# A change to a kernel

A Trainium2 kernel in raw Bass. Each change is traced through the code before it is run; then its result is given, and at the end why.

## The inputs

From the reference program:

~~~python
kernel_name = 'mk_decoder_preln_d2_seqx_r4_00baa5'
~~~

The reference program's inputs, by name, type and shape:

~~~text
x: float32 [2, 1024, 256]
ctx_768: float32 [2, 154, 192]
L0_attn_w_q: float32 [16, 16]
L0_attn_b_q: float32 [16, 16]
L0_attn_phi_q: float32 [16, 16]
L0_attn_w_k: float32 [16, 16]
L0_attn_b_k: float32 [16, 16]
L0_attn_phi_k: float32 [16, 16]
L0_attn_w_v: float32 [16, 16]
L0_attn_b_v: float32 [16, 16]
L0_attn_w_out: float32 [256]
L0_attn_b_out: float32 [256]
L0_xattn_ln1_g: float32 [256]
L0_xattn_ln1_b: float32 [256]
L0_xattn_ln2_g: float32 [192]
L0_xattn_ln2_b: float32 [192]
L0_xattn_Wq: float32 [256, 256]
L0_xattn_bq: float32 [256]
L0_xattn_Wk: float32 [192, 256]
L0_xattn_bk: float32 [256]
L0_xattn_Wv: float32 [192, 256]
L0_xattn_bv: float32 [256]
L0_xattn_Wo: float32 [256, 256]
L0_xattn_bo: float32 [256]
L0_ffn_gate_weight: float32 [8, 256]
L0_ffn_e_score_correction_bias: float32 [8]
L0_ffn_gate_proj: float32 [8, 128, 256]
L0_ffn_up_proj: float32 [8, 128, 256]
L0_ffn_down_proj: float32 [8, 256, 128]
L1_attn_q_w: float32 [256, 256]
L1_attn_q_b: float32 [256]
L1_attn_k_w: float32 [256, 256]
L1_attn_k_b: float32 [256]
L1_attn_v_w: float32 [256, 512]
L1_attn_v_b: float32 [512]
L1_attn_g_w: float32 [256, 512]
L1_attn_g_b: float32 [512]
L1_attn_o_w: float32 [512, 256]
L1_attn_o_b: float32 [256]
L1_xattn_Wq: float32 [256, 512]
L1_xattn_Wk: float32 [192, 512]
L1_xattn_Wv: float32 [192, 512]
L1_xattn_Wo: float32 [512, 256]
L1_xattn_bo: float32 [256]
L1_ffn_k0: bool [512, 1024]
L1_ffn_k1: bool [1024, 1024]
L1_ffn_k2: bool [1024, 256]
L1_ffn_s0: float32 []
L1_ffn_s1: float32 []
L1_ffn_s2: float32 []
~~~

## The kernel

This version passes the check below. Parts that the changes do not touch are left out, as marked.

~~~python
from contextlib import ExitStack
import itertools
import math
import numpy as np
import concourse.bass as bass
from concourse import mybir
from concourse.alu_op_type import AluOpType as ALU
ACT = mybir.ActivationFunctionType
F32 = mybir.dt.float32
F16 = mybir.dt.float16
BF16 = mybir.dt.bfloat16
U8 = mybir.dt.uint8
U32 = mybir.dt.uint32
AX_X = mybir.AxisListType.X
P = 128
B, S, D = 2, 1024, 256
NT = B * S // P
# ... lines 18 to 43 left out
        self.eng, self.sem, self.base, self.seen = eng, sem, 0, 0
# ... lines 45 to 51 left out
        self.before = self.base + self.seen
# ... lines 53 to 56 left out
def wait(eng, sem, n):
    if not (isinstance(n, int) and n <= 0):
        eng.wait_ge(sem, n)
QUADS, SLOTS, EXPS = 8, 9, 12
RING = 24
ROOT2 = math.sqrt(2.0)
QUADS, SLOTS, EXPS = 8, 9, 12
RING = 24
ROOT2 = math.sqrt(2.0)
QUADS, SLOTS, EXPS = 8, 9, 12
RING = 24
ROOT2 = math.sqrt(2.0)
PER_RADIAN = TABLE / (2 * math.pi)
QUADS, SLOTS, EXPS = 8, 9, 12
RING = 24
ROOT2 = math.sqrt(2.0)
PER_RADIAN = TABLE / (2 * math.pi)
QUADS, SLOTS, EXPS = 8, 9, 12
RING = 24
ROOT2 = math.sqrt(2.0)
PER_RADIAN = TABLE / (2 * math.pi)
def table_attention(nc, x, ins, early):
    with ExitStack() as ctx:
        sb = lambda n, s, d=F32: ctx.enter_context(nc.sbuf_tensor(f"t_{n}", s, d))
        signals = ctx.enter_context(Signals(nc))
        sem = lambda n: signals.new(f"t_{n}")
        ps = lambda n, s, d=F32: ctx.enter_context(nc.psum_tensor(f"t_{n}", s, d))
        ident = sb("ident", [P, P])
# ... lines 85 to 93 left out
        pT = sb("pT", [P, RING, 512])
# ... lines 95 to 129 left out
        GROUPS = QUADS // 2
# ... lines 131 to 217 left out
        def _(v):
# ... lines 219 to 226 left out
            def variances(b):
# ... lines 228 to 230 left out
                s0, s1, s2, s3 = (sm[:, k, tiles] for k in range(4))
# ... lines 232 to 235 left out
                v.scalar_tensor_tensor(s3, s1, 1.0 / D, s0, ALU.mult, ALU.add).then_inc(var_ready, 1)
# ... lines 237 to 243 left out
            def normalise(t0, t1, done):
                for t in range(t0, t1):
                    v.tensor_scalar(xn[:, t], x[:, t, :], sm[:, 2, t:t + 1], sm[:, 4, t:t + 1],
                                    ALU.subtract, ALU.mult).then_inc(done, 1)
# ... lines 248 to 328 left out
            def copy_o(g, j):
                v.wait_ge(weighed, SLOTS * g + LAST_SLOT[j] + 1)
# ... lines 331 to 346 left out
            def pre_o(n):
                t0, tiles, c0, wide = place_of(n)
# ... lines 349 to 356 left out
            def post_o(n):
                t0, tiles, c0, wide = place_of(n)
# ... lines 359 to 455 left out
        def _(a):
# ... lines 457 to 493 left out
            def copy_o(g, j):
                a.wait_ge(weighed, SLOTS * g + LAST_SLOT[j] + 1)
                if g:
                    a.wait_ge(ot_turned, 2 * (g - 1) + j + 1)
                a.copy(oT[:, j, :], ot[j][:]).then_inc(ot_copied, 1)
# ... lines 499 to 507 left out
            for h in range(2):
# ... lines 509 to 514 left out
                for c, (w, parts) in enumerate(((cosines, cos_parts), (sines, sin_parts))):
                    a.wait_ge(formed, 2 * h + 1 + c)
                    a.copy(parts[:, :, 0, 512 * h:512 * h + 512], piece(w)).then_inc(rounded, 1)
# ... lines 518 to 634 left out
CTX, CK = 154, 192
# ... lines 636 to 639 left out
class Rows:
    RING = 4
    def __init__(self, nc, ctx, signals, name, x, room):
        sb = lambda n, s, d=F32: ctx.enter_context(nc.sbuf_tensor(f"{name}_{n}", s, d))
        sem = lambda n: signals.new(f"{name}_{n}")
# ... lines 645 to 696 left out
    def high(self, a, n):
        if n % 2 == 0:
            a.wait_ge(self.nm_ready, n // 2 + 1)
        for t in (2 * n, 2 * n + 1):
            wait(a, self.turned, t - self.RING + 1)
            a.activation(self.xh[:, t % self.RING, 0, :], self.x[:, t, :], ACT.Identity, bias=self.sm[:, 0, t:t + 1], scale=self.sm[:, 3, t:t + 1]).then_inc(self.xh_ready, 1)
    def low(self, v, own, n):
# ... lines 704 to 706 left out
        for t in (2 * n, 2 * n + 1):
            v.wait_ge(own.sem, own.base + own.seen - 1 + t % 2)
            v.wait_ge(self.xh_ready, t + 1)
            wait(v, self.turned, t - self.RING + 1)
            v.tensor_tensor(self.xh[:, t % self.RING, 1, :], self.xn[:, t % 2, :], self.xh[:, t % self.RING, 0, :], ALU.subtract).then_inc(self.xn_ready, 1)
# ... lines 712 to 717 left out
    def copy(self, a, t, d):
        a.wait_ge(self.turned, t + 1)
        a.copy(self.tile(t), d.rearrange("p (c k) -> p c k", c=4)).then_inc(self.xT_ready, 1)
QSCALE = (512 // 8) ** -0.5 / WGAIN
class Opening:
    SPANS, FIRST = ((0, 4), (4, 10), (10, NT)), 2
    def __init__(self, signals, x, room):
        sem = lambda n: signals.new(f"op_{n}")
# ... lines 726 to 729 left out
        self.ident = room[:, 1280:1280 + P]
        self.qT = room[:, 1408:2432].rearrange("p (t c k) -> p t c k", t=2, c=4)
# ... lines 732 to 762 left out
    def normalise(self, a, t):
        a.wait_ge(self.nm_ready, 1 + sum(t >= n for n, _ in self.SPANS[1:]))
        wait(a, self.x_turned, t - 1)
        a.activation(self.xn[:, t % 2, :], self.x[:, t, :], ACT.Identity, bias=self.sm[:, 0, t:t + 1], scale=self.sm[:, 3, t:t + 1]).then_inc(self.normed, 1)
# ... lines 767 to 774 left out
    def high(self, a, t, ps):
        a.wait_ge(self.x_turned, t + 1)
        a.copy(self.xT[:, t % 2, 0:2, :], ps[:, 0:D].rearrange("p (c k) -> p c k", c=2)).then_inc(self.x_high, 1)
# ... lines 778 to 780 left out
    def project(self, t_, t, keys, psq):
        if t >= self.FIRST:
            t_.wait_ge(self.q_copied, t)
        t_.wait_ge(self.x_split, t + 1)
        for ec in range(4):
            for c in range(2):
                for px, pw in ((0, 0), (0, 1), (1, 0)):
                    last = t_.matmul(psq[:, P * ec:P * ec + P], keys.wq16[:, pw, c, P * ec:P * ec + P], self.xT[:, t % 2, 2 * px + c, :],
                                     start=(ec + c + px + pw == 0), stop=(c + px == 2), skip_group_check=True)
        last.then_inc(self.q_ready, 1)
    def copy_q(self, a, t, psq):
        a.wait_ge(self.q_ready, t + 1)
        a.mul(self.qT[:, t % 2].rearrange("p c k -> p (c k)"), psq[:], QSCALE).then_inc(self.q_copied, 1)
class Early:
    def __init__(self, nc, ctx, signals):
        sb = lambda n, s, d=F32: ctx.enter_context(nc.sbuf_tensor(f"ce_{n}", s, d))
# ... lines 797 to 822 left out
class Keys:
    NH, SLOTS = 8, 10
# ... lines 825 to 829 left out
        sb = lambda n, s, d=F32: ctx.enter_context(nc.sbuf_tensor(f"ck_{n}", s, d))
        sem = lambda n: signals.new(f"ck_{n}")
        self.kT = sb("kT", [P, 4, B * CTX])
# ... lines 833 to 852 left out
        self.ident = ahead.ident
        self.cT, self.ps = cT, psum
# ... lines 855 to 902 left out
        ps = self.ps[:, i % 2, :]
# ... lines 904 to 920 left out
    def step_high(self, a, i):
        kind, c = self.STEPS[i]
        a.wait_ge(self.prod, i + 1)
        if kind == "k":
            a.mul(self.kT[:, c, :], self.ps[:, i % 2, 0:B * CTX], 1.0 / WGAIN).then_inc(self.k_used, 1)
# ... lines 926 to 934 left out
    def step_product(self, t_, i):
        mm = t_.matmul
        kind, c = self.STEPS[i]
        ps = self.ps[:, i % 2, :]
# ... lines 939 to 971 left out
def single_attention(nc, x, ins, lent, keys, ahead, early, routes):
    SCALE = E1 ** -0.5
    PAIRS, RINGS = NT // 2, 4
    SPANS = ((0, 4), (4, 10), (10, NT))
    CHUNKS = ((0, P), (P, P), (2 * P, B * CTX - 2 * P))
    LO = Keys.LO_ROW
    THREE = ((0, 0), (0, 1), (1, 0))
    with ExitStack() as ctx:
        sb = lambda n, s, d=F32: ctx.enter_context(nc.sbuf_tensor(f"c0_{n}", s, d))
        signals = ctx.enter_context(Signals(nc))
        sem = lambda n: signals.new(f"c0_{n}")
        ps = lambda n, s, d=F32: ctx.enter_context(nc.psum_tensor(f"c0_{n}", s, d))
# ... lines 984 to 998 left out
        mx, rec = sb("mx", [P, 2, 2]), sb("rec", [P, 2, 2, 2])
        pn = sb("pn", [P, 2, 2, 2, P])
        pT = sb("pT", [P, 2, 2, 4, P], F16)
# ... lines 1002 to 1004 left out
        psx, pss, pst, pso, extra = ps("psx", [P, 512]), ps("pss", [P, 2, 512]), ps("pst", [P, 512]), ps("pso", [P, 512]), ps("extra", [P, 512])
        keys.borrow(ahead, early.cT, ps("keys", [P, 2, 512]))
        ident = keys.ident
# ... lines 1008 to 1018 left out
        scored, max_ready, exp_done, rec_ready, p_turned, p_high, p_split = (
            sem(n) for n in ("scored", "max_ready", "exp_done", "rec_ready", "p_turned", "p_high", "p_split"))
        out_ready, x_done = sem("out_ready"), sem("x_done")
# ... lines 1022 to 1030 left out
        A_BANK = [pst[:, 0:B * CTX], pso[:, 0:B * CTX]]
        VO_BANK = extra[:]
        def inside(p):
            return 0 <= p < PAIRS
        def two(a):
            return a.rearrange("p (b k) -> p b k", b=B)
        def tokens(k):
            c0, n = CHUNKS[k]
            return (pss[0:n, 0, 0:CK], extra[0:n, 0:CK], pss[0:n, 1, 0:CK])[k], n
        def back(c):
            return pst[:, 0:B * CTX] if c == 0 else pso[0:CK - P, 0:B * CTX]
# ... lines 1042 to 1056 left out
        def _(g):
# ... lines 1058 to 1073 left out
            g.memset(pn[:, :, :, 1, :], 0.0).then_inc(made, 1)
# ... lines 1075 to 1087 left out
        def _(v):
# ... lines 1089 to 1129 left out
            def x_low(p):
                if inside(p):
                    v.wait_ge(x_high, p + 1)
                    v.tensor_tensor(xT[:, p % RINGS, 2:4, :], psx[:].rearrange("p (c k) -> p c k", c=2), xT[:, p % RINGS, 0:2, :], ALU.subtract).then_inc(x_split, 1)
            def maxima(p):
                if inside(p):
                    v.wait_ge(scored, p + 1)
                    wait(v, exp_done, p - 1)
                    v.tensor_reduce(mx[:, p % 2, :], two(pss[:, p % 2, 0:2 * CTX]), AX_X, ALU.max, negate=True).then_inc(max_ready, 1)
            def shares(p):
                if inside(p):
                    q = p % 2
                    v.wait_ge(exp_done, p + 1)
                    wait(v, x_done, p - 1)
                    L(v.tensor_scalar(rec[:, q, 0], pn[:, q, :, 1, REST], XSCALE, None, ALU.mult))
                    v.reciprocal(rec[:, q, 1], rec[:, q, 0]).then_inc(rec_ready, 1)
            def p_low(p):
                if inside(p):
                    q = p % 2
                    v.wait_ge(p_high, p + 1)
                    v.tensor_tensor(pT[:, q, 1].rearrange("p s k -> p (s k)"), pst[:], pT[:, q, 0].rearrange("p s k -> p (s k)"), ALU.subtract).then_inc(p_split, 1)
            def add(p):
                if inside(p):
                    v.wait_ge(out_ready, p + 1)
                    v.wait_ge(rec_ready, p + 1)
                    for i in range(2):
                        t = 2 * p + i
                        last = v.scalar_tensor_tensor(x[:, t, :], pso[:, D * i:D * i + D], rec[:, p % 2, 1, i:i + 1], x[:, t, :], ALU.mult, ALU.add)
                    last.then_inc(x_done, 1)
            def woven(s):
                if s in WEIGH_OUT:
                    vo_low(WEIGH_OUT.index(s))
# ... lines 1162 to 1189 left out
            x_low(0)
# ... lines 1191 to 1204 left out
            v.scalar_tensor_tensor(row[r], extra[r, 0:B * CTX], SCALE, row_high[r], ALU.mult, ALU.subtract).then_inc(row_ready, 1)
            offsets(1)
            x_low(1)
            keys.low_of(v, 2)
            keys.low_of(v, 3)
            for s in STEPS:
# ... lines 1211 to 1213 left out
                p_low(s - 1)
                maxima(s + 1)
                if s >= 0:
                    x_low(s + 2)
# ... lines 1218 to 1243 left out
        def _(a):
# ... lines 1245 to 1247 left out
            def normalise(p):
                if inside(p):
                    a.wait_ge(nm_ready, 1 + sum(2 * p >= t0 for t0, _ in SPANS[1:]))
                    wait(a, x_turned, p - 1)
                    for t in (2 * p, 2 * p + 1):
                        a.activation(xn[:, t % 4, :], x[:, t, :], ACT.Identity, bias=sm[:, 0, t:t + 1], scale=sm[:, 3, t:t + 1]).then_inc(normed, 1)
            def high_x(p):
                if inside(p):
                    a.wait_ge(x_turned, p + 1)
                    wait(a, scored, p - RINGS + 1)
                    a.copy(xT[:, p % RINGS, 0:2, :], psx[:].rearrange("p (c k) -> p c k", c=2)).then_inc(x_high, 1)
# ... lines 1259 to 1264 left out
            def exps(p):
                if inside(p):
                    q = p % 2
                    a.wait_ge(max_ready, p + 1)
                    a.wait_ge(made, 6)
                    wait(a, p_turned, p - 1)
                    wait(a, rec_ready, p - 1)
                    for i in range(2):
                        flat = pn[:, q, i].rearrange("p s k -> p (s k)")
                        last = a.activation(flat[:, 0:CTX], pss[:, q, CTX * i:CTX * i + CTX], ACT.Exp, bias=mx[:, q, i:i + 1], scale=1.0, accum_out=flat[:, CTX:CTX + 1])
                    last.then_inc(exp_done, 1)
            def high_p(p):
                if inside(p):
                    a.wait_ge(p_turned, p + 1)
                    wait(a, out_ready, p - 1)
                    a.copy(pT[:, p % 2, 0].rearrange("p s k -> p (s k)"), pst[:]).then_inc(p_high, 1)
            def woven(s):
                if s in WEIGH_OUT:
                    b = WEIGH_OUT.index(s)
# ... lines 1284 to 1290 left out
            normalise(0)
# ... lines 1292 to 1296 left out
            normalise(1)
# ... lines 1298 to 1305 left out
            a.copy(c16[:, 0, 0, :], full[:, 0, :]).then_inc(c_high, 1)
# ... lines 1307 to 1319 left out
            a.mul(row_high[r], extra[r, 0:B * CTX], SCALE).then_inc(row_hi, 1)
            a.mul(row[0:1], extra[0:1, 0:B * CTX], SCALE).then_inc(row_hi, 1)
            high_x(1)
            normalise(2)
# ... lines 1324 to 1326 left out
            for s in STEPS:
                woven(s)
                exps(s + 1)
# ... lines 1330 to 1332 left out
                high_p(s)
                high_x(s + 3)
                normalise(s + 4)
# ... lines 1336 to 1346 left out
                if s in (7, 8):
                    for t in (2 * s - 14, 2 * s - 13):
                        routes.copy(a, t, TURNED[t % 2])
# ... lines 1350 to 1352 left out
        def _(t_):
            mm = t_.matmul
            def parted(d, pairs):
                todo = [(l[:, pl], r[:, pr]) for l, r in pairs for pl, pr in THREE]
                for n, (l, r) in enumerate(todo):
                    last = mm(d, l, r, start=(n == 0), stop=(n == len(todo) - 1))
                return last
            def turn_x(p):
                if inside(p):
                    t_.wait_ge(normed, 2 * p + 2)
                    wait(t_, x_split, p)
                    for c in range(2):
                        for i in range(2):
                            last = t_.transpose(psx[:, 2 * P * c + P * i:2 * P * c + P * i + P], xn[:, (2 * p + i) % 4, P * c:P * c + P], ident[:])
                    last.then_inc(x_turned, 1)
            def project(n):
                w = wk16 if n < 2 else wv16
                c = n % 2
                if n == 0:
                    t_.wait_ge(c_split, 2)
                    t_.wait_ge(in_split, 4)
                    t_.wait_ge(c_mid, 1)
                    t_.wait_ge(c_ends, 2)
                if n >= 2:
                    t_.wait_ge(in_split, 4)
                    t_.wait_ge(a_split, n - 1)
                parted(KV_BANK[n], [(w[0:r, :, ch, P * c:P * c + P], c16[0:r, :, ch, :]) for ch, r in ((0, P), (1, CK - P))]).then_inc(kv_made, 1)
            def score(p):
                if inside(p):
                    b, q, r = p // (PAIRS // B), p % 2, p % RINGS
                    t_.wait_ge(x_split, p + 1)
                    wait(t_, exp_done, p - 1)
                    for i in range(2):
                        d = pss[:, q, CTX * i:CTX * i + CTX]
                        for c in range(2):
                            for px, pw in THREE:
                                mm(d, xT[:, r, 2 * px + c, P * i:P * i + P], A[:, pw, c, b, :], start=(i + c + px + pw == 0), stop=False, skip_group_check=True)
                        last = mm(d, one16[:], row[:, CTX * b:CTX * b + CTX], start=False, stop=True, skip_group_check=True)
                    last.then_inc(scored, 1)
            def turn_p(p):
                if inside(p):
                    t_.wait_ge(exp_done, p + 1)
                    wait(t_, p_split, p)
                    if p == 0:
                        t_.wait_ge(kv_split, 3)
                    for k in range(4):
                        last = t_.transpose(pst[:, P * k:P * k + P], pn[:, p % 2, k // 2, k % 2, :], ident[:])
                    last.then_inc(p_turned, 1)
            def output(p):
                if inside(p):
                    b, q = p // (PAIRS // B), p % 2
                    t_.wait_ge(p_split, p + 1)
# ... lines 1405 to 1407 left out
                    for i in range(2):
                        for k in range(2):
                            for pa, pw in THREE:
                                last = mm(pso[:, D * i:D * i + D], pT[:, q, pa, 2 * i + k, :], VO[:, pw, b, k, :],
                                          start=(i + k + pa + pw == 0), stop=(k + pa == 2), skip_group_check=True)
                    last.then_inc(out_ready, 1)
            def woven(s):
                if s in WEIGH_OUT:
                    weigh_out(WEIGH_OUT.index(s))
                for i in WOVEN.get(s, ()):
                    keys.step_product(t_, i)
            def weigh_out(b):
# ... lines 1420 to 1428 left out
                for n, (ec, (pv, pw)) in enumerate((ec, pp) for ec in range(2) for pp in THREE):
                    mm(d[:, 0:D], v16[:, pv, ec, CTX * b:CTX * b + P], wo16[:, pw, ec, :], start=(n == 0), stop=(n == 5), skip_group_check=True)
                mm(d[:, D:2 * D], keys.pick, bo16[:], start=False, stop=False, skip_group_check=True)
                for n, (ec, (pv, pw)) in enumerate((ec, pp) for ec in range(2) for pp in THREE):
                    last = mm(d[0:REST, D:2 * D], v16[:, pv, ec, CTX * b + P:CTX * b + CTX], wo16[:, pw, ec, :], start=False, stop=(n == 5), skip_group_check=True)
# ... lines 1434 to 1436 left out
            for k, (c0, n) in enumerate(CHUNKS):
                d, _ = tokens(k)
                t_.transpose(d[:, 0:P], early.cT[:, 0, c0:c0 + n], ident[:])
                last = t_.transpose(d[:, P:CK], early.cT[0:CK - P, 1, c0:c0 + n], ident[0:CK - P, 0:CK - P])
                if k:
                    last.then_inc(c_turned, 1)
            turn_x(0)
            t_.wait_ge(c_mid, 1)
            t_.wait_ge(c_ends, 2)
            for c, r in ((0, P), (1, CK - P)):
                for k, (c0, n) in enumerate(CHUNKS):
                    last = t_.transpose(back(c)[:, c0:c0 + n], cn[0:n, k, P * c:P * c + r], ident[0:n, 0:n])
# ... lines 1449 to 1452 left out
            for ec in range(2):
                for dc in range(2):
                    last = mm(extra[:, 500 + ec:501 + ec], wq[:, dc, P * ec:P * ec + P], early.gain[:, dc, 1:2], start=(ec + dc == 0), stop=(dc == 1), skip_group_check=True)
            last.then_inc(qb_made, 1)
            project(0)
            project(1)
            turn_x(1)
            t_.wait_ge(kv_split, 2)
            t_.wait_ge(in_split, 5)
            for c in range(2):
                parted(A_BANK[c], [(wqT16[:, :, ec, P * c:P * c + P], k16[:, :, ec, :]) for ec in range(2)]).then_inc(a_made, 1)
            t_.wait_ge(qb_ready, 1)
            for ec in range(2):
                last = mm(extra[0:LO + 1, 0:B * CTX], qb[:, ec, :], kfull[:, ec, :], start=(ec == 0), stop=(ec == 1))
# ... lines 1467 to 1470 left out
            for s in STEPS:
                score(s + 1)
                output(s - 2)
                if s == -1:
                    project(2)
                    project(3)
                woven(s)
                turn_p(s)
                turn_x(s + 3)
                if s == 7:
                    t_.wait_ge(lent.made, 5)
                    t_.wait_ge(vo_split, 2)
                    t_.wait_ge(x_split, PAIRS)
                if s in (7, 8):
                    for t in (2 * s - 14, 2 * s - 13):
                        routes.turn(t_, t, TURNED[t % 2], lent.id16, t - 1)
                if s == 9:
                    routes.logit(t_, 0, psl)
def headed_attention(nc, x, ins, keys, signs, rows, opening):
    NH, SLOTS = Keys.NH, Keys.SLOTS
# ... lines 1491 to 1497 stand in the diff
        sem = lambda n: signals.new(f"c1_{n}")
        ps = lambda n, s, d=F32: ctx.enter_context(nc.psum_tensor(f"c1_{n}", s, d))
        x_split = opening.x_split
# ... lines 1501 to 1514 stand in the diff
        STEPS = range(-1, NT + 4)
        def inside(t):
# ... lines 1517 to 1526 stand in the diff
            def weigh_rest(t):
# ... lines 1528 to 1534 stand in the diff
            own.link(g.memset(pn[:, :, NH, Keys.ONE_AT:Keys.ONE_AT + 1], 1.0))
            signs.identity(g, own)
            for s in STEPS:
                weigh_rest(s - 1)
                if s == 2:
                    opening.power(g, 2)
                signs.on_gpsimd(g, own, s)
                if s == 1:
                    rows.constants(g)
                if s in (10, 14):
                    rows.power(g, (s - 10) // 4)
        @block.vector
        def _(v):
            own = Tally(v, s_v)
            L = own.link
            def x_low(t):
                if inside(t) and t >= opening.FIRST:
                    opening.low(v, t, psx)
            def maxima(t, j):
                if inside(t):
                    if j == 0:
                        wait(v, exp_done, 3 * (t - 1))
                        v.wait_ge(two_scored, t + 1)
                    else:
# ... lines 1559 to 1565 stand in the diff
                    v.wait_ge(exp_done, 3 * (t + 1))
# ... lines 1567 to 1594 stand in the diff
                if s == 2:
                    opening.statistics(v, own, 2)
                    opening.spread(v, own, 2)
                if s == 4:
                    opening.offsets(v, 2)
                if s in (7, 8):
                    v.wait_ge(x_done, 2 * s - 12)
                    rows.statistics(v, own, 2 * s - 14, 2 * s - 12)
                if s == 9:
                    rows.spread(v, own, 0)
                if s == 11:
                    rows.offsets(v, 0)
                if s in (12, 13):
                    rows.low(v, own, s - 12)
                if s in (10, 11):
                    v.wait_ge(x_done, 2 * s - 14)
# ... lines 1611 to 1618 left out
        def _(a):
            def normalise(t):
                if inside(t) and t >= opening.FIRST + 2:
                    opening.normalise(a, t)
            def high_x(t):
                if inside(t) and t >= opening.FIRST:
                    a.wait_ge(q_ready, t - 1)
                    opening.high(a, t, psx)
            def copy_q(t):
                if inside(t) and t >= opening.FIRST:
                    wait(a, scored, 2 * (t - 1))
                    wait(a, two_scored, t - 1)
                    opening.copy_q(a, t, psq)
            def exps(t, j):
                if inside(t):
                    q, k = t % 2, FIRST[j]
                    a.wait_ge(max_ready, 3 * t + j + 1)
                    if j == 0:
# ... lines 1637 to 1663 stand in the diff
                if s in (16, 17):
                    rows.high(a, s - 14)
                for t in TURN_AT.get(s, ()):
                    rows.copy(a, t, ROW_BANKS[t % 2])
        @block.tensor
        def _(t_):
            mm = t_.matmul
            three = ((0, 0), (0, 1), (1, 0))
            def turn_x(t):
                if inside(t) and t >= opening.FIRST:
                    opening.turn(t_, t, psx)
            def project(t):
                if inside(t) and t >= opening.FIRST:
                    opening.project(t_, t, keys, psq)
            def score(t):
                if inside(t):
# ... lines 1680 to 1726 stand in the diff
                    if t % 2:
                        t_.wait_ge(q_copied, NT)
                    rows.turn(t_, t, ROW_BANKS[t % 2], signs.id16, t - 1)
NE = 8
WSCALE = 64.0
NBLK, BT = 4, 512
class Lent:
    def __init__(self, nc, ctx, signals):
        sb = lambda n, s, d=F32: ctx.enter_context(nc.sbuf_tensor(f"gw_{n}", s, d))
        self.raw = sb("raw", [P, 3, 2048])
        self.parts = [sb(n, [P, 2, 2048], F16) for n in ("gate", "up", "down")]
        self.landed = [signals.new(f"gw_landed{j}") for j in range(3)]
        self.high_done, self.low_done = signals.new("gw_high_done"), signals.new("gw_low_done")
        self.id16 = sb("id16", [P, P], F16)
        self.limit, self.after = sb("limit", [P, NE]), sb("after", [P, NE, NE])
        self.cwT, self.pick = sb("cwT", [P, B * S], F16), sb("pick", [P, NE, P], F16)
# ... lines 1743 to 1777 left out
class Routes(Rows):
    def __init__(self, nc, ctx, signals, x, room):
        super().__init__(nc, ctx, signals, "mr", x, room)
        sb = lambda n, s, d=F32: ctx.enter_context(nc.sbuf_tensor(f"mr_{n}", s, d))
        sem = lambda n: signals.new(f"mr_{n}")
# ... lines 1783 to 1785 left out
        self.s, self.sc = sb("s", [P, NT, NE]), sb("sc", [P, TPB, NE])
        self.grp, self.cnt4, self.cnt8, self.den = sb("grp", [P, TPB, 4]), sb("cnt4", [P, TPB, 4]), sb("cnt8", [P, TPB, NE]), sb("den", [P, TPB])
        self.gt, self.below = sb("gt", [P, TPB, NE, NE]), sb("below", [P, TPB, NE])
        self.cw16 = sb("cw16", [P, NT, 2, NE], F16)
# ... lines 1790 to 1807 left out
    def copy_weights(self, a, b, psw, lent):
        a.wait_ge(self.cw_turned, b + 1)
        a.copy(lent.cwT[0:2 * NE, BT * b:BT * b + BT], psw).then_inc(self.cwT_ready, 1)
# ... lines 1811 to 1826 left out
    def among(self, v, own, vals, n, top, lent):
        TPB, L = BT // P, own.link
        other = vals.unsqueeze(2).broadcast_to((P, TPB, n, n))
        this = vals.unsqueeze(3).broadcast_to((P, TPB, n, n))
# ... lines 1831 to 1833 left out
        own.mark(v.tensor_reduce(top, above, AX_X, ALU.add))
        L(v.tensor_reduce(below, above.rearrange("p t i j -> p t j i"), AX_X, ALU.add))
# ... lines 1836 to 1847 left out
    def choice(self, v, own, b, lent):
# ... lines 1849 to 1852 left out
        L(v.tensor_reduce(den[:], s, AX_X, ALU.add))
# ... lines 1854 to 1858 left out
def experts(nc, x, ins, lent, ahead, routes):
    with ExitStack() as ctx:
        sb = lambda n, s, d=F32: ctx.enter_context(nc.sbuf_tensor(f"m_{n}", s, d))
        signals = ctx.enter_context(Signals(nc))
        sem = lambda n: signals.new(f"m_{n}")
        ps = lambda n, s, d=F32: ctx.enter_context(nc.psum_tensor(f"m_{n}", s, d))
# ... lines 1865 to 1877 left out
        psx = shared.bitcast(F16)[:, 512:1024]
# ... lines 1879 to 1902 left out
        def _(v):
# ... lines 1904 to 1928 left out
            for n in range(NBLK * NE):
# ... lines 1930 to 1935 left out
                if b + 1 < NBLK:
# ... lines 1937 to 1940 left out
                    if e in TILES_AT:
                        routes.low(v, own, 2 * (b + 1) + TILES_AT.index(e))
# ... lines 1943 to 1950 left out
        def _(a):
# ... lines 1952 to 1958 left out
            def high(n):
# ... lines 1960 to 1962 left out
                a.copy(hp[:, n % 3, 0, :], h[:, n % 2, :]).then_inc(hi_done, 1)
            gate(0)
            routes.copy_weights(a, 0, psw, lent)
            for n in range(1, NBLK * NE):
# ... lines 1967 to 1969 left out
                if b + 1 < NBLK:
                    t = TPB * (b + 1)
                    if e == TILES_AT[0]:
                        routes.high(a, 2 * b + 2)
                        routes.copy(a, t, psx)
                    if e == TILES_AT[1]:
                        routes.high(a, 2 * b + 3)
                        routes.copy(a, t + 1, psx)
                        routes.copy(a, t + 2, psx)
                    if e == LOGITS_AT:
                        routes.copy(a, t + 3, psx)
# ... lines 1981 to 1986 left out
        def _(t_):
            mm = t_.matmul
            t_.wait_ge(lent.made, 5)
            def gate_up(n):
                b, e, k = n // NE, n % NE, n % 2
                for w, d, s in ((gw, psg[:, k, :], g_ready), (uw, psu[:, k, :], u_ready)):
                    if n >= 2:
                        t_.wait_ge(silu_done if w is gw else h_ready, n - 1)
                    for c in range(2):
                        for px, pw in ((0, 0), (0, 1), (1, 0)):
                            last = mm(d, w[:, pw, 1024 * c + P * e:1024 * c + P * e + P], routes.block(b)[:, 2 * px + c, :],
# ... lines 1998 to 2006 left out
                mm(psc[:, 0, :], pick[:, e, :], cwT[:, BT * b:BT * b + BT], start=True, stop=True).then_inc(u_ready, 1)
            def project(n):
                b, e, k = n // NE, n % NE, n % 3
                t_.wait_ge(parts_done, n + 1)
                if n == 0:
                    t_.wait_ge(lent.low_done, 6)
                if e == 0 and b:
                    t_.wait_ge(added, b)
                for j in range(4):
                    for ph_, pw in ((0, 0), (0, 1), (1, 0)):
                        last = mm(acc[:, j, :], hp[:, k, ph_, P * j:P * j + P], dw[:, pw, D * e:D * e + D],
                                  start=(e == 0 and j % 2 == 0 and ph_ + pw == 0), stop=(e == NE - 1 and ph_ == 1), skip_group_check=True)
                last.then_inc(down, 1)
# ... lines 2020 to 2022 left out
            for n in range(2, NBLK * NE + 2):
# ... lines 2024 to 2027 left out
                if b + 1 < NBLK:
                    if e == TILES_AT[1]:
                        routes.turn(t_, t + 1, psx, id16, t + 1)
                    if e == LOGITS_AT:
                        routes.turn(t_, t + 3, psx, id16, t + 3)
                project(n - 2)
                if b + 1 < NBLK:
                    if e in TILES_AT:
                        routes.turn(t_, t + 2 * TILES_AT.index(e), psx, id16, t + 2 * TILES_AT.index(e))
# ... lines 2037 to 2040 left out
                if (b, e) == (NBLK - 1, 0):
                    t_.wait_ge(routes.xT_ready, NT)
# ... lines 2043 to 2045 left out
VC = VD + 1
# ... lines 2047 to 2068 left out
class Ahead:
    SPANS = ((0, 4), (4, 12), (12, NT))
    NB = 1536 + D
    LO_ROW = 32
    def __init__(self, nc, ctx, signals, x):
        sb = lambda n, s, d=F32: ctx.enter_context(nc.sbuf_tensor(f"ra_{n}", s, d))
        sem = lambda n: signals.new(f"ra_{n}")
        self.x = x
        self.st, self.sm = sb("st", [P, NT, 6]), sb("sm", [P, 5, NT])
        self.xn = sb("xn", [P, 2, D])
        self.xT = sb("xT", [P, 4, B * S], F16)
        self.ident = sb("ident", [P, P])
# ... lines 2081 to 2100 left out
        self.last = room[:, 4096:4096 + 1536]
# ... lines 2102 to 2118 left out
    def constants(self, g, own):
# ... lines 2120 to 2123 left out
        own.link(g.memset(self.ident[:], 0.0))
        g.affine_select(out=self.ident[:], in_=self.ident[:], compare_op=ALU.not_equal, fill=1.0, base=0,
# ... lines 2126 to 2166 left out
    def turn(self, t_, t, ps):
        t_.wait_ge(self.normed, t + 1)
        wait(t_, self.ready, t)
        for c in range(2):
            last = t_.transpose(ps[:, P * c:P * c + P], self.xn[:, t % 2, P * c:P * c + P], self.ident[:])
        last.then_inc(self.turned, 1)
    def high(self, a, t, ps):
        a.wait_ge(self.turned, t + 1)
        a.copy(self.xT[:, 0:2, P * t:P * t + P], ps[:, 0:2 * P].rearrange("p (c k) -> p c k", c=2)).then_inc(self.high_done, 1)
# ... lines 2176 to 2179 left out
    def turn_two(self, t_, t, ps):
        t_.wait_ge(self.normed, t + 2)
        wait(t_, self.ready, t)
        for i in range(2):
            for c in range(2):
                to = P * (2 * i + c)
                last = t_.transpose(ps[:, to:to + P], self.xn[:, i, P * c:P * c + P], self.ident[:])
# ... lines 2187 to 2189 left out
    def high_two(self, a, t, ps):
        a.wait_ge(self.turned, t + 2)
        a.copy(self.two(0, t), ps.rearrange("p (i c k) -> p i c k", i=2, c=2)).then_inc(self.high_done, 2)
# ... lines 2193 to 2215 left out
    def rotated_high_first(self, a, ps):
        parts, heads = self.parts_first(ps)
        a.wait_ge(self.rot_done, 1)
        a.copy(parts[:, :, :, 0:KD], heads).then_inc(self.rot_high, 1)
# ... lines 2220 to 2312 left out
def retention(nc, x, ins, ahead, opening, keys):
    with ExitStack() as ctx:
        sb = lambda n, s, d=F32: ctx.enter_context(nc.sbuf_tensor(f"r_{n}", s, d))
        signals = ctx.enter_context(Signals(nc))
        sem = lambda n: signals.new(f"r_{n}")
        ps = lambda n, s, d=F32: ctx.enter_context(nc.psum_tensor(f"r_{n}", s, d))
        psq, psv = ps("psq", [P, 512]), ps("psv", [P, 512])
        ptr = ps("ptr", [P, 512])
        pss = ps("pss", [P, 2, 512])
        pso = ps("pso", [P, 2, 512])
# ... lines 2323 to 2350 left out
        def inside(t):
            return 0 <= t < NT
        def turned_parts(t):
            return rot[:, t % ROTS] if t else ahead.rot0
        def upto(eng, s, n):
            if n > 0:
                eng.wait_ge(s, min(n, NT))
        STEPS = range(-2, NT + 3)
        FIRST = 4
# ... lines 2360 to 2417 left out
        def _(v):
# ... lines 2419 to 2433 left out
            def x_low(t):
                if inside(t) and t >= FIRST:
                    ahead.low(v, t, psq)
# ... lines 2437 to 2449 left out
            def centre(t):
                if inside(t):
# ... lines 2452 to 2457 left out
                    v.tensor_reduce(sm[:, q, 1, :], sq[:], AX_X, ALU.add).then_inc(sq_used, 1)
            def rotate(t):
                if inside(t) and t:
# ... lines 2461 to 2471 left out
                    v.tensor_tensor(psq[:], psq[:], rb[:], ALU.add).then_inc(rot_done, 1)
# ... lines 2473 to 2524 left out
        def _(a):
            def squares(t):
                if inside(t):
# ... lines 2528 to 2531 left out
                    a.copy(cen[:, q].rearrange("p (a h) d -> p a h d", a=2), heads[:, :, :, 0:VD]).then_inc(cen_done, 1)
                    wait(a, sq_used, t)
                    a.activation(sq[:].rearrange("p (a h) d -> p a h d", a=2), heads, ACT.Square, scale=VD ** -0.5).then_inc(sq_done, 1)
            def high(t, j):
                if inside(t):
# ... lines 2537 to 2539 left out
                    a.copy(att[:, t % 2, 0, 2 * j:2 * j + 2].rearrange("p h g m -> p (h g m)"), pss[:].rearrange("p j m -> p (j m)")).then_inc(hi_done, 1)
            def copy_turned(t, n, turned, done):
                if inside(t):
# ... lines 2543 to 2546 left out
                    a.copy(qkT[:, t % 2, which].rearrange("p a g m -> p (a g m)"), ptr16[:, 0:wide]).then_inc(done, 1)
            def rotated_high(t):
                if inside(t) and t:
# ... lines 2550 to 2552 left out
                    a.copy(turned_parts(t)[:, 0:2, :, 0:KD], psq[:].rearrange("p (a h d) -> p a h d", a=2, h=HR)).then_inc(rot_high, 1)
# ... lines 2554 to 2569 left out
            def z_high(t):
                if inside(t):
                    a.wait_ge(z_turned, t + 1)
                    wait(a, o_ready, t - 1)
                    a.copy(zT[:, t % 2, 0].rearrange("p c m -> p (c m)"), ptr[:]).then_inc(zhi_done, 1)
# ... lines 2575 to 2610 left out
        def _(t_):
            mm = t_.matmul
            t_.wait_ge(ahead.made, 3)
            def score(t, half):
                if inside(t):
                    q = t % 2
                    if half == 0:
                        t_.wait_ge(k_copied, t + 1)
                        wait(t_, lo_done, 2 * t)
                    else:
                        t_.wait_ge(lo_done, 2 * t + 1)
                    for g in range(4):
                        for j in range(2):
                            h = 2 * half + j
                            r = slice(32 * h, 32 * h + 32)
                            mm(pss[:, j, P * g:P * g + P], qkT[r, q, 1, g, :], qkT[r, q, 0, g, :], start=(g == 0), stop=False, skip_group_check=True)
                        for j in range(2):
                            h = 2 * half + j
                            r = slice(32 * h, 32 * h + 32)
                            last = mm(pss[:, j, P * g:P * g + P], qkT[r, q, 2, g, :], qkT[r, q, 0, g, :], start=False, stop=True, skip_group_check=True)
                    last.then_inc(scored, 1)
            def weigh(t):
                if inside(t):
# ... lines 2634 to 2640 left out
                    for g in range(4):
                        bank, c0 = g // 2, 4 * VC * (g % 2)
# ... lines 2643 to 2651 left out
            def project(t, d, c0, done):
                todo = [(xT[:, 2 * px + c, P * t:P * t + P], w16[:, pw, c, c0:c0 + 512]) for c in range(2) for px, pw in ((0, 0), (0, 1), (1, 0))]
                for i, (l, r) in enumerate(todo):
                    last = mm(d, l, r, start=(i == 0), stop=(i == len(todo) - 1))
                last.then_inc(done, 1)
# ... lines 2657 to 2708 left out
            def turn_x(t):
                if inside(t) and t >= FIRST:
                    t_.wait_ge(rot_low, t - 1)
                    ahead.turn(t_, t, psq)
# ... lines 2713 to 2725 left out
            for s in STEPS:
# ... lines 2727 to 2742 left out
                if s == NT:
                    t_.wait_ge(rot_low, NT)
                    t_.wait_ge(lo_done, 2 * NT)
# ... lines 2746 to 2753 left out
        sb = lambda n, s, d=F32: ctx.enter_context(nc.sbuf_tensor(f"fs_{n}", s, d))
        sem = lambda n: signals.new(f"fs_{n}")
# ... lines 2756 to 2804 left out
        to, left, right, op = todo[n]
# ... lines 2806 to 2815 left out
def signed_ffn(nc, x, ins, out, signs, rows, keys, room):
    with ExitStack() as ctx:
        sb = lambda n, s, d=F32: ctx.enter_context(nc.sbuf_tensor(f"f_{n}", s, d))
        signals = ctx.enter_context(Signals(nc))
        sem = lambda n: signals.new(f"f_{n}")
        ps = lambda n, s, d=F32: ctx.enter_context(nc.psum_tensor(f"f_{n}", s, d))
# ... lines 2822 to 2840 left out
        acc, psx = ps("acc", [P, 2, D]), ps("psx", [P, 2, 512], F16)
# ... lines 2842 to 2850 left out
        CHUNKS = (0, 4, 1, 5, 2, 6, 3, 7)
# ... lines 2852 to 2857 left out
        def raw_parts(b, i):
            n, bank = CHUNKS[i], tile_bank(b, i)
# ... lines 2860 to 2900 left out
        def _(v):
# ... lines 2902 to 2940 left out
            def add(b, j, bank):
                for t in (TPB * b + j, TPB * b + j + 1):
                    v.wait_ge(summed, TPB * b + j + 2)
                    v.scalar_tensor_tensor(x[:, t, :], bank[:, t % 2, :], signs.sign[:, 5:6], x[:, t, :], ALU.mult, ALU.add).then_inc(added, 1)
# ... lines 2945 to 3005 left out
        def _(a):
# ... lines 3007 to 3015 left out
            def token_high(b, i, j):
# ... lines 3017 to 3022 left out
                a.copy(tm[:, b % 2, 0, i, j], hf[i][j]).then_inc(t_high, 1)
# ... lines 3024 to 3027 left out
            def keep(u, done, into, freed, kept):
                a.wait_ge(done, u + 1)
                wait(a, freed, u - 1)
                a.copy(into[u % 2], halves(z[u % 2])).then_inc(kept, 1)
# ... lines 3032 to 3099 left out
        def _(t_):
            mm = t_.matmul
            def tile(b, i):
                n, bank = CHUNKS[i], tile_bank(b, i)
# ... lines 3104 to 3168 left out
            def sums(b, j, bank):
                if j % 2 == 0:
                    wait(t_, added, TPB * b + (j if bank is acc else 0))
# ... lines 3172 to 3261 left out
def laid_out(a):
    flat = lambda n, *axes: np.ascontiguousarray(a[n].transpose(*axes))
# ... lines 3264 to 3274 left out
    for to, n in (("gateT", "gate_proj"), ("upT", "up_proj"), ("downT", "down_proj")):
# ... lines 3276 to 3291 left out
~~~

## The check

Each version is built for the chip and then run in the instruction-level simulator with its race detector on. The run must end, and the outputs must be finite and agree with the reference within bounds. A version can fail by a data race, a semaphore race, a deadlock, NaN or inf, wrong values, a read of memory that it has not written, or a refusal by the build. The simulator fills memory that was never written with NaN and refuses most reads of bytes that still belong to an earlier tile. The race detector takes semaphore waits and drains, with what follows from them, as order. Queue order serves between TensorE's matmuls and transposes, except in the row-tile case below; on another engine it does not order a compute instruction's write after an earlier compute instruction's read, whatever the distance. It also counts as data races, when nothing orders them, two engines on one PSUM bank and 32-partition quadrant, reads included; two matmuls from different row tiles of one tiling mode into one bank and quadrant; and two Pool instructions in which different Q7 cores both read or both write the same 16 partitions, the cores being counted from each operand's start partition. A wait on an engine's compute instruction covers its earlier compute instructions. Most reads of SBUF or PSUM bytes last written under another tensor's name are refused, padding included.

## Change 1, to the kernel above

~~~diff
--- before.py
+++ after.py
@@ -1491,7 +1491,8 @@
     BANKS = ((0, 2, 4), (1, 3, 5), (6, 7))
     ORDER = (6, 1, 0, 3, 2, 7, 4, 5)
     FIRST = (2, 0, 1)
-    GROUPS = ((1, 4, 8), (0, 0, 4), (0, 8, 10))
+    RING, LAST = 5, NT - 1
+    GROUPS = ((3, 4, 8), (4, 0, 4), (0, 8, 10))
     with ExitStack() as ctx:
         sb = lambda n, s, d=F32: ctx.enter_context(nc.sbuf_tensor(f"c1_{n}", s, d))
         signals = ctx.enter_context(Signals(nc))
@@ -1501,14 +1502,15 @@
         qT, q_ready, q_copied = opening.qT, opening.q_ready, opening.q_copied
         mx, tot = sb("mx", [P, 2, 9]), sb("tot", [P, 2, 2, NH])
         pt, pn = sb("pt", [P, 2, NH, CTX]), sb("pn", [P, 2, SLOTS, P])
-        pT = sb("pT", [P, 2, 2, SLOTS, P], F16)
+        ph, pT = sb("ph", [P, 2, 2, SLOTS, P], F16), sb("pT", [P, 2, 2, SLOTS, P], F16)
         ident = opening.ident
-        psx, psq, pss, pst, pso = ps("psx", [P, 512]), ps("psq", [P, 512]), ps("pss", [P, 3, 512]), ps("pst", [P, 2, 512]), ps("pso", [P, 512])
+        psx, psq, pss, pso = ps("psx", [P, 512]), ps("psq", [P, 512]), ps("pss", [P, RING, 512]), ps("pso", [P, 512])
         s_v, s_g = sem("s_v"), sem("s_g")
         max_ready, exp_done = sem("max_ready"), sem("exp_done")
         six_scored, two_scored, scored = sem("six_scored"), sem("two_scored"), sem("scored")
         total_ready, main_weighed, rest_weighed, p_turned, p_high, p_split = (
             sem(n) for n in ("total_ready", "main_weighed", "rest_weighed", "p_turned", "p_high", "p_split"))
+        parted_high, parted, p_landed = sem("parted_high"), sem("parted"), [sem(f"p_landed{q}") for q in range(2)]
         out_ready, x_done = sem("out_ready"), sem("x_done")
         TURN_AT = {NT - 2: (0,), NT - 1: (1, 2), NT: (3,)}
         ROW_BANKS = (psx.bitcast(F16)[:, 512:1024], psq.bitcast(F16)[:, 0:512])
@@ -1517,10 +1519,16 @@
             return 0 <= t < NT
         def flat(a):
             return a.rearrange("p s k -> p (s k)")
+        def bank(t, k):
+            return (3 * t + FIRST.index(k)) % RING
         block = ctx.enter_context(nc.Block())
         @block.sync
         def _(sp):
             signs.load(sp, ins)
+            for t in range(LAST):
+                sp.wait_ge(parted, t + 1)
+                wait(sp, out_ready, t - 1)
+                sp.dma_start(pT[:, t % 2].rearrange("p a s k -> p (a s) k"), ph[:, t % 2].rearrange("p a s k -> p (a s k)"), transpose=True).then_inc(p_landed[t % 2], 16)
         @block.gpsimd
         def _(g):
             own = Tally(g, s_g)
@@ -1528,7 +1536,7 @@
                 if inside(t):
                     q = t % 2
                     g.wait_ge(total_ready, t + 1)
-                    wait(g, p_turned, 3 * (t - 1))
+                    wait(g, parted, t - 1)
                     rest = pn[:, q, NH:SLOTS, :].rearrange("p g (h k) -> p (g h) k", k=32)[:, :, 0:REST]
                     g.tensor_tensor(rest, pt[:, q, :, P:CTX], tot[:, q, 1, :].unsqueeze(2).broadcast_to((P, NH, REST)), ALU.mult).then_inc(rest_weighed, 1)
             own.link(g.memset(pn[:, :, NH:SLOTS, :], 0.0))
@@ -1559,7 +1567,7 @@
                         v.wait_ge(scored, 2 * t + 2)
                     k = FIRST[j]
                     n = len(BANKS[k])
-                    v.tensor_reduce(mx[:, t % 2, 3 * k:3 * k + n], pss[:, k, 0:n * CTX].rearrange("p (h k) -> p h k", k=CTX), AX_X, ALU.max, negate=True).then_inc(max_ready, 1)
+                    v.tensor_reduce(mx[:, t % 2, 3 * k:3 * k + n], pss[:, bank(t, k), 0:n * CTX].rearrange("p (h k) -> p h k", k=CTX), AX_X, ALU.max, negate=True).then_inc(max_ready, 1)
             def weigh(t):
                 if inside(t):
                     q = t % 2
@@ -1567,28 +1575,32 @@
                     wait(v, rest_weighed, t - 1)
                     v.reciprocal(tot[:, q, 1, :], tot[:, q, 0, :]).then_inc(total_ready, 1)
                     v.wait_ge(total_ready, t + 1)
-                    wait(v, p_turned, 3 * (t - 1))
+                    wait(v, parted, t - 1)
                     v.tensor_tensor(pn[:, q, 0:NH, :], pt[:, q, :, 0:P], tot[:, q, 1, :].unsqueeze(2).broadcast_to((P, NH, P)), ALU.mult).then_inc(main_weighed, 1)
+            def part_low(t):
+                if inside(t) and t < LAST:
+                    q = t % 2
+                    v.wait_ge(parted_high, t + 1)
+                    v.tensor_tensor(flat(ph[:, q, 1]), flat(pn[:, q]), flat(ph[:, q, 0]), ALU.subtract).then_inc(parted, 1)
             def p_low(t, j):
-                if inside(t):
-                    q = t % 2
-                    bank, a, b = GROUPS[j]
-                    v.wait_ge(p_high, 3 * t + j + 1)
-                    v.tensor_tensor(flat(pT[:, q, 1, a:b, :]), pst[:, bank, 0:P * (b - a)], flat(pT[:, q, 0, a:b, :]), ALU.subtract).then_inc(p_split, 1)
+                if t == LAST:
+                    b, s0, s1 = GROUPS[j]
+                    v.wait_ge(p_high, j + 1)
+                    v.tensor_tensor(flat(pT[:, t % 2, 1, s0:s1, :]), pss[:, b, 0:P * (s1 - s0)], flat(pT[:, t % 2, 0, s0:s1, :]), ALU.subtract).then_inc(p_split, 1)
             def add(t):
                 if inside(t):
                     v.wait_ge(out_ready, t + 1)
                     v.scalar_tensor_tensor(x[:, t, :], pso[:, 0:D], 1.0 / XSCALE, x[:, t, :], ALU.mult, ALU.add).then_inc(x_done, 1)
             for s in STEPS:
-                x_low(s + 1)
-                p_low(s - 2, 1)
+                maxima(s, 0)
                 weigh(s - 1)
+                for j in range(3):
+                    p_low(s - 1, j)
+                maxima(s, 1)
+                maxima(s, 2)
+                x_low(s + 2)
+                part_low(s - 1)
                 add(s - 3)
-                p_low(s - 2, 2)
-                maxima(s, 0)
-                maxima(s, 1)
-                p_low(s - 1, 0)
-                maxima(s, 2)
                 if s == 0:
                     signs.scales(v)
                 signs.on_vector(v, s - 1)
@@ -1637,27 +1649,33 @@
                         wait(a, main_weighed, t - 1)
                         wait(a, rest_weighed, t - 1)
                     for n, h in enumerate(BANKS[k]):
-                        last = a.activation(pt[:, q, h, :], pss[:, k, n * CTX:n * CTX + CTX], ACT.Exp,
+                        last = a.activation(pt[:, q, h, :], pss[:, bank(t, k), n * CTX:n * CTX + CTX], ACT.Exp,
                                             bias=mx[:, q, 3 * k + n:3 * k + n + 1], scale=1.0, accum_out=tot[:, q, 0, h:h + 1])
                     last.then_inc(exp_done, 1)
+            def part_high(t):
+                if inside(t) and t < LAST:
+                    q = t % 2
+                    a.wait_ge(main_weighed, t + 1)
+                    a.wait_ge(rest_weighed, t + 1)
+                    wait(a, p_landed[q], 16 * (t // 2))
+                    a.copy(flat(ph[:, q, 0]), flat(pn[:, q])).then_inc(parted_high, 1)
             def high_p(t, j):
-                if inside(t):
-                    q = t % 2
-                    bank, b0, b1 = GROUPS[j]
-                    a.wait_ge(p_turned, 3 * t + j + 1)
+                if t == LAST:
+                    b, s0, s1 = GROUPS[j]
+                    a.wait_ge(p_turned, j + 1)
                     if j == 0:
                         wait(a, out_ready, t - 1)
-                    a.copy(flat(pT[:, q, 0, b0:b1, :]), pst[:, bank, 0:P * (b1 - b0)]).then_inc(p_high, 1)
+                    a.copy(flat(pT[:, t % 2, 0, s0:s1, :]), pss[:, b, 0:P * (s1 - s0)]).then_inc(p_high, 1)
             for s in STEPS:
+                exps(s, 0)
                 high_x(s + 2)
-                high_p(s - 2, 2)
-                normalise(s + 4)
-                high_p(s - 1, 0)
-                exps(s, 0)
-                high_p(s - 1, 1)
+                part_high(s - 1)
+                for j in range(3):
+                    high_p(s - 1, j)
                 exps(s, 1)
                 exps(s, 2)
-                copy_q(s + 1)
+                normalise(s + 4)
+                copy_q(s + 2)
                 signs.on_scalar(a, s)
                 if s in (11, 12):
                     rows.high(a, s - 11)
@@ -1680,47 +1698,45 @@
                     b, q = t // TB, t % 2
                     t_.wait_ge(q_copied, t + 1)
                     for n, h in enumerate(ORDER):
-                        if n == 0:
-                            wait(t_, exp_done, 3 * t)
+                        k, c0 = next((k, CTX * hs.index(h)) for k, hs in enumerate(BANKS) if h in hs)
+                        if n < 3:
+                            wait(t_, exp_done, 3 * t + FIRST.index(k) - RING + 1)
                         if h == 7:
                             t_.wait_ge(six_scored, t + 1)
-                        k, c0 = next((k, CTX * hs.index(h)) for k, hs in enumerate(BANKS) if h in hs)
                         r = slice(64 * (h % 2), 64 * (h % 2) + 64)
-                        last = mm(pss[:, k, c0:c0 + CTX], qT[r, q, h // 2, :], keys.kT[r, h // 2, CTX * b:CTX * b + CTX],
+                        last = mm(pss[:, bank(t, k), c0:c0 + CTX], qT[r, q, h // 2, :], keys.kT[r, h // 2, CTX * b:CTX * b + CTX],
                                   start=(c0 == 0), stop=True, skip_group_check=True)
                         if h in (4, 5, 6, 7):
                             last.then_inc({6: six_scored, 7: two_scored}.get(h, scored), 1)
             def turn_p(t, j):
-                if inside(t):
-                    bank, a, b = GROUPS[j]
+                if t == LAST:
+                    b, s0, s1 = GROUPS[j]
                     if j == 0:
                         t_.wait_ge(main_weighed, t + 1)
-                        wait(t_, p_split, 3 * (t - 1) + 1 if t else 0)
-                    if j == 1:
-                        wait(t_, p_split, 3 * t)
                     if j == 2:
                         t_.wait_ge(rest_weighed, t + 1)
-                        t_.wait_ge(p_split, 3 * t + 2)
-                    for k in range(a, b):
-                        last = t_.transpose(pst[:, bank, P * (k - a):P * (k - a) + P], pn[:, t % 2, k, :], ident)
+                    for k in range(s0, s1):
+                        last = t_.transpose(pss[:, b, P * (k - s0):P * (k - s0) + P], pn[:, t % 2, k, :], ident)
                     last.then_inc(p_turned, 1)
             def output(t):
                 if inside(t):
                     b, q = t // TB, t % 2
-                    t_.wait_ge(p_split, 3 * (t + 1))
+                    if t < LAST:
+                        t_.wait_ge(p_landed[q], 16 * (t // 2 + 1))
+                    else:
+                        t_.wait_ge(p_split, 3)
                     wait(t_, x_done, t)
                     todo = [(pT[:, q, pa, k, :], keys.VO[:, pw, b, k, :]) for k in range(SLOTS) for pa, pw in three]
                     for n, (l, r) in enumerate(todo):
                         last = mm(pso[:, 0:D], l, r, start=(n == 0), stop=(n == len(todo) - 1))
                     last.then_inc(out_ready, 1)
             for s in STEPS:
-                turn_p(s - 1, 0)
-                turn_p(s - 1, 1)
-                project(s + 1)
+                score(s + 1)
+                project(s + 2)
+                turn_x(s + 3)
+                for j in range(3):
+                    turn_p(s - 1, j)
                 output(s - 2)
-                turn_x(s + 3)
-                turn_p(s - 1, 2)
-                score(s + 1)
                 for t in TURN_AT.get(s, ()):
                     t_.wait_ge(signs.made, 1)
                     t_.wait_ge(x_split, NT)
~~~

### Trace

1. Hunks in the diff's order.
- Constants: `RING, LAST = 5, NT - 1` (5 and 15). `GROUPS` becomes `((3,4,8),(4,0,4),(0,8,10))`, naming `pss` banks.
- Allocation: adds `ph` F16 [P,2,2,10,128]. `pst` goes and `pss` grows to 5 banks. New semaphores are `parted_high`, `parted` and two `p_landed`.
- `bank(t, k)` maps a score group to a ring bank. Sync gains 15 DMA transposes `ph` -> `pT`.
- GpSimd `weigh_rest` waits on `parted`, not `p_turned`.
- Vector: `maxima` uses ring banks, `weigh` waits on `parted`, `part_low` is new, `p_low` serves t = 15 only, and the step order changes.
- Scalar: `exps` uses ring banks, `part_high` is new, `high_p` serves t = 15 only, and the order changes.
- TensorE: `score` waits per bank, `turn_p` serves t = 15 only, `output` waits on `p_landed`, and the order changes.

2. PSUM space. Before: 1+1+3+2+1 = 8 banks. After: `psx` 1, `psq` 1, `pss` 5, `pso` 1 = 8. `ph` adds 2·2·10·128·2 = 10240 bytes per partition. The SBUF total cannot be formed, because many allocations are left out.

3. Does the ring map match the waits? `FIRST = (2,0,1)`, so groups 2, 0, 1 have indices 0, 1, 2, and item m = 3t + index uses bank m % 5. The previous user is m-5, whose exp is done at `exp_done` >= m-4. The code waits for `3 * t + FIRST.index(k) - RING + 1` = m-4. In `ORDER`, n = 0, 1, 2 are heads 6, 1, 0, the first of groups 2, 1, 0, so each bank has its wait before its first write.
- t=0: all counts are below 1, so no wait.
- t=1: -1, 1, 0. Head 1 goes to bank 0 after item 0.
- t=7: 17, 19, 18.
- t=15: 41, 43, 42.
`exps` waits on `max_ready`, so the Vector read of the old bank is covered too.

4. Row tiles. Heads 6 and 7 share a bank with different row tiles; `t_.wait_ge(six_scored, t + 1)` stands before head 7. Groups 0 and 1 are all even and all odd. A ring bank passing from an odd group to an even one goes through `exp_done`, which follows the old matmuls' completion. Each bank's first head has c0 = 0 and therefore `start=True`; later heads write disjoint columns whose bits are clear.

5. Two engines on one bank: can score(t+1) write a bank that maxima(t) reads? The banks meet only where 3+j-j' = 5, so j=2, j'=0. That write waits for `exp_done` >= 3t+1, after item 3t was read by both engines. No conflict is left.

6. `pn` reuse. weigh(t) and weigh_rest(t) wait `parted` >= t-1, that is part_low(t-2) done. part_low waited `parted_high`, so the Scalar read is ordered too. For t=15 the wait is 14, reachable since `parted` ends at 15. part_low's same-engine read of slots 0 to 7 passes through Scalar, which waited `main_weighed`; slots 8 and 9 go through `rest_weighed`. Their zeros and the 1.0 are earlier GpSimd instructions, covered by that wait. No byte of the full `flat(pn[:, q])` read is unwritten.

7. `ph` reuse. part_high(t) waits `p_landed[q]` >= 16·(t//2): t=0,1 none; t=2 needs 16 from DMA 0; t=14 needs 112 from DMAs 0 to 12. part_low follows through `parted_high`. The DMA starts after `parted` >= t+1, which covers both halves.

8. `pT` reuse and semaphore counting. DMA t waits `out_ready` >= t-1, so output(t-2) has read the slot. output(t) waits 16·(t//2+1). Two DMAs of one parity cannot be in flight together: DMA t+2 needs output(t), which needed DMA t landed in full. This keeps the Trainium skill's DMA rule of one semaphore per in-flight slot. For t=15, `high_p` waits `out_ready` >= 14, after output(13) read slot 1.

9. DMA transpose legality. It is issued from SP, 2-byte, 128 partitions, destination in SBUF, as the Trainium skill's DMA transpose constraints ask. Each `ph[:, q]` row is 2560 elements in 20 blocks of 128, and the output is [128, 20, 128] with block c holding the transpose of block c. The values equal the old ones: the F16 high part and the F16 residual of the same F32 number, only split before the transpose. Whether the builder chunks a 3-D output like this is not printed. All the new transposes use one stream; any transpose on another queue would be in left-out lines.

10. The last tile. turn_p(15) writes banks 3, 4, 0. Items 43, 44 and 45 last used them, and `main_weighed` >= 16 implies `exp_done` >= 48. Group 2 also waits `rest_weighed` 16. `high_p` j waits `p_turned` j+1, `p_low` j waits `p_high` j+1, and output(15) waits `p_split` 3. These semaphores now count only three each, matching.

11. Deadlock by hand, first trips. PE s=-1: score(0), turn_x(2). PE s=0: score(1) needs `exp_done` 1, from exps(0,0), the first Scalar work of s=0. project(2) needs x_low(2), placed after maxima(0,2), which needs only score(0). copy_q(2) then needs project(2). Scalar s=1: exps(1,0), high_x(3) on turn_x(3) from PE s=0, part_high(0) on weigh(0), then exps(1,1). Vector does weigh(0) before maxima(1,1) and part_low(0) after x_low(3), so nothing circles.

12. Middle trip s=7. PE score(8) needs `exp_done` 22 = exps(7,0), which needs maxima(7,0) and score(7) from s=6. output(5) needs DMA 5, hence part_low(5) of Vector s=6 and output(3). It also needs `x_done` 5, from add(4) at Vector s=7, which needs output(4) of PE s=6. All close.

13. Tail. PE s=16: turn_p(15) comes before output(14). Vector s=16 does p_low(15), then add(13), which output(14) needs; p_low needs only turn_p and `out_ready` 14 from s=15. The row turns at s=14 need `x_split` 16, from x_low(15) at Vector s=13, and `q_copied` 16, from copy_q(15) at Scalar s=13. Both were moved earlier, not later.

14. Could the queue in front block? `signs.load(sp, ins)` precedes the transposes on SP; if it waited on later steps, DMA 0 would starve. Its lines are left out. Likewise part_low(s-1) now needs weigh_rest(s-1) ahead of `signs.on_vector(v, s - 1)`, and waits inside `signs.on_gpsimd` are unseen. No cycle shows in the printed lines.

15. Weighing. Every printed buffer handoff closes with exact counts. The riskiest new access is the DMA write of `pT` read by output(t); `t_.wait_ge(p_landed[q], 16 * (t // 2 + 1))` closes it. The residual risks are a hidden wait in `signs.load` or the `signs` steps, SBUF space, and the 3-D transpose form. The forecast is a pass.

Verdict before the run: it passes the check (chance of passing: 69 in 100).

### Result

The version passed the check.

## Why change 1 passed

A near version failed with a semaphore race:

~~~text
SemaphoreRace: SP (I-12200) increments semaphore 163:c1_p_landed from 16 to 32 and is not ordered after PE (I-13353)'s wait for it >= 16, which can be met by SP (I-12198) (incremented it to 16) and also by this update: on hardware the wait may pass after either.
~~~

From that version to this one:

~~~diff
--- before.py
+++ after.py
@@ -1511,5 +1511,5 @@
         total_ready, main_weighed, rest_weighed, p_turned, p_high, p_split = (
             sem(n) for n in ("total_ready", "main_weighed", "rest_weighed", "p_turned", "p_high", "p_split"))
-        parted_high, parted, p_landed = sem("parted_high"), sem("parted"), sem("p_landed")
+        parted_high, parted, p_landed = sem("parted_high"), sem("parted"), [sem(f"p_landed{q}") for q in range(2)]
         out_ready, x_done = sem("out_ready"), sem("x_done")
         TURN_AT = {NT - 2: (0,), NT - 1: (1, 2), NT: (3,)}
@@ -1529,5 +1529,5 @@
                 sp.wait_ge(parted, t + 1)
                 wait(sp, out_ready, t - 1)
-                sp.dma_start(pT[:, t % 2].rearrange("p a s k -> p (a s) k"), ph[:, t % 2].rearrange("p a s k -> p (a s k)"), transpose=True).then_inc(p_landed, 16)
+                sp.dma_start(pT[:, t % 2].rearrange("p a s k -> p (a s) k"), ph[:, t % 2].rearrange("p a s k -> p (a s k)"), transpose=True).then_inc(p_landed[t % 2], 16)
         @block.gpsimd
         def _(g):
@@ -1658,5 +1658,5 @@
                     a.wait_ge(main_weighed, t + 1)
                     a.wait_ge(rest_weighed, t + 1)
-                    wait(a, p_landed, 16 * (t - 1))
+                    wait(a, p_landed[q], 16 * (t // 2))
                     a.copy(flat(ph[:, q, 0]), flat(pn[:, q])).then_inc(parted_high, 1)
             def high_p(t, j):
@@ -1723,5 +1723,5 @@
                     b, q = t // TB, t % 2
                     if t < LAST:
-                        t_.wait_ge(p_landed, 16 * (t + 1))
+                        t_.wait_ge(p_landed[q], 16 * (t // 2 + 1))
                     else:
                         t_.wait_ge(p_split, 3)
~~~

The easiest place to break was the landing count of the new DMA transposes. DMA 1 waits for `parted` 2, and `wait(sp, out_ready, t - 1)` is no wait at t = 1, so it can be in flight beside DMA 0. In the near version both raise one `p_landed`. The message shows TensorE's wait for >= 16 and SP's update from 16 to 32 with no order between them; likely these are output(0) and DMA 1.

The passing version keeps one semaphore per parity: `.then_inc(p_landed[t % 2], 16)`, with TensorE waiting for `16 * (t // 2 + 1)`. The next increment of the same semaphore is DMA t+2. It waits for `out_ready` t+1, so output(t) and its wait are done. Scalar's wait for `16 * (t // 2)` is ordered as well: part_high(t) precedes `parted_high`, part_low(t), `parted` t+1 and then DMA t. So each wait can be met by one DMA only.

The deciding rule is behind the message: an update that is ordered neither after a wait nor after the increments that the wait counted, and that could also meet it, is a race. The Trainium skill's DMA page gives the chip's reason: up to 16 engines finish independently, so a later DMA's early completions can fill the count of an earlier one. `pT` could then be read stale (not run on a chip).

The trace in hindsight. The forecast was right. Step 8 decided it: same-parity DMAs cannot overlap, because DMA t+2 needs output(t). It did not spell out the order of part_high's wait.

Step 7, "needs 112 from DMAs 0 to 12": false. 112 / 16 = 7, the even-numbered DMAs 0, 2, ..., 12; the odd ones raise the other semaphore.

Step 13, "The row turns at s=14 need ... `q_copied` 16": false. `TURN_AT` gives only t = 0 at s = 14, and `if t % 2` puts that wait first at t = 1, s = 15.

The pass settles, for the build and simulator, the open doubts on SBUF space, the 3-D transpose form and hidden waits in `signs.load` and the other `signs` steps. Steps 2, 9 and 14 left these open on unprinted lines.

To carry over. When DMAs alternating over two slots replace an ordered copy, check whether the next DMA on the same completion semaphore can start both before the DMAs counted so far have landed and before every wait on the present count has passed; if it can, use one semaphore per slot and recount the waits per slot.
